# Attention, routing and expert phases put into one engine block, with semaphore waits in place of the barrier, and the low-part weight splits rescheduled

A Trainium2 kernel in raw Bass, reviewed for correctness before it was run.

## The reference

~~~python
import numpy as np
import jax
import jax.numpy as jnp
def _softmax(x, axis=-1):
    return jax.nn.softmax(x, axis=axis)
def _gelu(x):
    return jax.nn.gelu(x, approximate=True)
def _silu(x):
    return jax.nn.silu(x)
def _sigmoid(x):
    return jax.nn.sigmoid(x)
def _layernorm(x, axis=-1, eps=1e-05):
    m = jnp.mean(x, axis=axis, keepdims=True)
    v = jnp.var(x, axis=axis, keepdims=True)
    return (x - m) / jnp.sqrt(v + eps)
def _scatter_add(tgt, idx, src, axis=0):
    return tgt.at[idx].add(src)
def _segment_sum(src, seg, n):
    return jax.ops.segment_sum(src, seg, n)
kernel_name = 'mk_adaln_d1_jaxref_r8_5782fc'
def setup_inputs(seed: int=0):
    np.random.seed(seed)
    _w = jnp.asarray
    def _L0_attn_setup():
        import jax, jax.numpy as jnp
        import numpy as np
        EMBED_DIM = 256
        NUM_HEADS = 16
        HEAD_DIM = EMBED_DIM // NUM_HEADS
        WINDOW = 64
        CHUNK = WINDOW
        SCALE = 1.0 / float(np.sqrt(HEAD_DIM))
        def _sliding_window_attention(q, k, v):
            B, H, S, D = q.shape
            C = CHUNK
            nc = S // C
            qc = q.reshape(B, H, nc, C, D)
            kp = jnp.pad(k, ((0, 0), (0, 0), (C, 0), (0, 0))).reshape(B, H, nc + 1, C, D)
            vp = jnp.pad(v, ((0, 0), (0, 0), (C, 0), (0, 0))).reshape(B, H, nc + 1, C, D)
            kc = jnp.concatenate([kp[:, :, :-1], kp[:, :, 1:]], axis=-2)
            vc = jnp.concatenate([vp[:, :, :-1], vp[:, :, 1:]], axis=-2)
            qa = jnp.arange(C)
            ka = jnp.arange(2 * C)
            diff = C + qa[:, None] - ka[None, :]
            base = (diff >= 0) & (diff <= WINDOW)
            kv_pos = (jnp.arange(nc)[:, None] - 1) * C + ka[None, :]
            mask = base[None, :, :] & (kv_pos >= 0)[:, None, :]
            scores = jnp.einsum('bhncd,bhnkd->bhnck', qc, kc) * SCALE
            scores = jnp.where(mask[None, None], scores, -jnp.inf)
            attn = jax.nn.softmax(scores, axis=-1)
            out = jnp.einsum('bhnck,bhnkd->bhncd', attn, vc)
            return out.reshape(B, H, S, D)
        key = jax.random.key(seed)
        k1, k2, k3 = jax.random.split(key, 3)
        B, S, E = (2, 512, EMBED_DIM)
        x = jax.random.normal(k1, (B, S, E), dtype=jnp.float32)
        w_qkv = jax.random.normal(k2, (3 * E, E), dtype=jnp.float32) * (1.0 / np.sqrt(E))
        w_out = jax.random.normal(k3, (E, E), dtype=jnp.float32) * (1.0 / np.sqrt(E))
        return {'x': x, 'w_qkv': w_qkv, 'w_out': w_out}
    _L0_attn_in = _L0_attn_setup()
    def _L0_ffn_setup():
        import jax, jax.numpy as jnp
        import numpy as np
        from jax import lax
        H = 256
        I = 176
        E = 16
        K = 4
        ISH = 2 * I
        B, S = (4, 256)
        def _router(xf, rg_w, ru_w, extra_scale, extra_bias):
            g = xf @ rg_w.T
            u = xf @ ru_w.T
            scores = jnp.abs(u * jax.nn.silu(g))
            probs = jax.nn.softmax(scores.astype(jnp.float32), axis=-1)
            biased = probs + extra_bias[None, :]
            _, idx = lax.top_k(biased, K)
            orig = 1.0 + probs * extra_scale[None, :]
            w = jnp.take_along_axis(orig, idx, axis=1).astype(xf.dtype)
            return (w, idx)
        key = jax.random.key(seed)
        ks = jax.random.split(key, 12)
        sc = 0.02
        return {'x': jax.random.normal(ks[0], (B, S, H), dtype=jnp.float32), 'rg_w': jax.random.normal(ks[1], (E, H), dtype=jnp.float32) * sc, 'ru_w': jax.random.normal(ks[2], (E, H), dtype=jnp.float32) * sc, 'extra_scale': jnp.zeros((E,), dtype=jnp.float32), 'extra_bias': jnp.zeros((E,), dtype=jnp.float32), 'Wg': jax.random.normal(ks[3], (E, I, H), dtype=jnp.float32) * sc, 'Wu': jax.random.normal(ks[4], (E, I, H), dtype=jnp.float32) * sc, 'Wd': jax.random.normal(ks[5], (E, H, I), dtype=jnp.float32) * sc, 'Sg': jax.random.normal(ks[6], (ISH, H), dtype=jnp.float32) * sc, 'Su': jax.random.normal(ks[7], (ISH, H), dtype=jnp.float32) * sc, 'Sd': jax.random.normal(ks[8], (H, ISH), dtype=jnp.float32) * sc}
    _L0_ffn_in = _L0_ffn_setup()
    _L0_c = _w((lambda *s: np.random.randn(*s).astype(np.float32) * 0.05)(1, 256))
    _L0_wmod = _w((lambda *s: np.random.randn(*s).astype(np.float32) * 0.05)(256, 6 * 256) * 256 ** (-0.5))
    _d = {'L0_attn_x': _L0_attn_in['x'], 'L0_attn_w_qkv': _L0_attn_in['w_qkv'], 'L0_attn_w_out': _L0_attn_in['w_out'], 'L0_ffn_rg_w': _L0_ffn_in['rg_w'], 'L0_ffn_ru_w': _L0_ffn_in['ru_w'], 'L0_ffn_extra_scale': _L0_ffn_in['extra_scale'], 'L0_ffn_extra_bias': _L0_ffn_in['extra_bias'], 'L0_ffn_Wg': _L0_ffn_in['Wg'], 'L0_ffn_Wu': _L0_ffn_in['Wu'], 'L0_ffn_Wd': _L0_ffn_in['Wd'], 'L0_ffn_Sg': _L0_ffn_in['Sg'], 'L0_ffn_Su': _L0_ffn_in['Su'], 'L0_ffn_Sd': _L0_ffn_in['Sd'], 'L0_c': _L0_c, 'L0_wmod': _L0_wmod}
    _x0 = _d['L0_attn_x']
    _d['L0_attn_x'] = jax.random.normal(jax.random.fold_in(jax.random.key(seed), 1), (1, 2048, 256), dtype=_x0.dtype)
    del _x0
    return _d
def reference(L0_attn_x, L0_attn_w_qkv, L0_attn_w_out, L0_ffn_rg_w, L0_ffn_ru_w, L0_ffn_extra_scale, L0_ffn_extra_bias, L0_ffn_Wg, L0_ffn_Wu, L0_ffn_Wd, L0_ffn_Sg, L0_ffn_Su, L0_ffn_Sd, L0_c, L0_wmod):
    def _L0_attn_ref(x, w_qkv, w_out):
        import jax, jax.numpy as jnp
        import numpy as np
        EMBED_DIM = 256
        NUM_HEADS = 16
        HEAD_DIM = EMBED_DIM // NUM_HEADS
        WINDOW = 64
        CHUNK = WINDOW
        SCALE = 1.0 / float(np.sqrt(HEAD_DIM))
        def _sliding_window_attention(q, k, v):
            B, H, S, D = q.shape
            C = CHUNK
            nc = S // C
            qc = q.reshape(B, H, nc, C, D)
            kp = jnp.pad(k, ((0, 0), (0, 0), (C, 0), (0, 0))).reshape(B, H, nc + 1, C, D)
            vp = jnp.pad(v, ((0, 0), (0, 0), (C, 0), (0, 0))).reshape(B, H, nc + 1, C, D)
            kc = jnp.concatenate([kp[:, :, :-1], kp[:, :, 1:]], axis=-2)
            vc = jnp.concatenate([vp[:, :, :-1], vp[:, :, 1:]], axis=-2)
            qa = jnp.arange(C)
            ka = jnp.arange(2 * C)
            diff = C + qa[:, None] - ka[None, :]
            base = (diff >= 0) & (diff <= WINDOW)
            kv_pos = (jnp.arange(nc)[:, None] - 1) * C + ka[None, :]
            mask = base[None, :, :] & (kv_pos >= 0)[:, None, :]
            scores = jnp.einsum('bhncd,bhnkd->bhnck', qc, kc) * SCALE
            scores = jnp.where(mask[None, None], scores, -jnp.inf)
            attn = jax.nn.softmax(scores, axis=-1)
            out = jnp.einsum('bhnck,bhnkd->bhncd', attn, vc)
            return out.reshape(B, H, S, D)
        B, S, E = x.shape
        H, D = (NUM_HEADS, HEAD_DIM)
        qkv = x @ w_qkv.T
        qkv = qkv.reshape(B, S, 3, H, D).transpose(2, 0, 3, 1, 4)
        q, k, v = (qkv[0], qkv[1], qkv[2])
        o = _sliding_window_attention(q, k, v)
        o = o.transpose(0, 2, 1, 3).reshape(B, S, E)
        return o @ w_out.T
    def _L0_ffn_ref(x, rg_w, ru_w, extra_scale, extra_bias, Wg, Wu, Wd, Sg, Su, Sd):
        import jax, jax.numpy as jnp
        import numpy as np
        from jax import lax
        H = 256
        I = 176
        E = 16
        K = 4
        ISH = 2 * I
        B, S = (4, 256)
        def _router(xf, rg_w, ru_w, extra_scale, extra_bias):
            g = xf @ rg_w.T
            u = xf @ ru_w.T
            scores = jnp.abs(u * jax.nn.silu(g))
            probs = jax.nn.softmax(scores.astype(jnp.float32), axis=-1)
            biased = probs + extra_bias[None, :]
            _, idx = lax.top_k(biased, K)
            orig = 1.0 + probs * extra_scale[None, :]
            w = jnp.take_along_axis(orig, idx, axis=1).astype(xf.dtype)
            return (w, idx)
        shape = x.shape
        xf = x.reshape(-1, H)
        w, idx = _router(xf, rg_w, ru_w, extra_scale, extra_bias)
        coeff = jnp.einsum('tk,tke->te', w, jax.nn.one_hot(idx, E, dtype=w.dtype))
        def step(y, ew):
            wg, wu, wd, c = ew
            h = jax.nn.silu(xf @ wg.T) * (xf @ wu.T)
            return (y + h @ wd.T * c[:, None], None)
        y0 = jnp.zeros_like(xf)
        y, _ = lax.scan(step, y0, (Wg, Wu, Wd, coeff.T))
        z = jax.nn.silu(xf @ Sg.T) * (xf @ Su.T) @ Sd.T
        return (y + z).reshape(shape)
    x = L0_attn_x
    mod = (_silu(L0_c) @ L0_wmod).reshape(L0_c.shape[0], 6, 1, -1)
    sa, ca, ga, sb, cb, gb = (mod[:, 0], mod[:, 1], mod[:, 2], mod[:, 3], mod[:, 4], mod[:, 5])
    ga = (2 * (ga >= 0) - 1) * jnp.maximum(jnp.abs(ga), 0.25)
    gb = (2 * (gb >= 0) - 1) * jnp.maximum(jnp.abs(gb), 0.25)
    h = _layernorm(x, axis=-1) * (1 + ca) + sa
    x = x + ga * _L0_attn_ref(h, L0_attn_w_qkv, L0_attn_w_out)
    h = _layernorm(x, axis=-1) * (1 + cb) + sb
    x = x + gb * _L0_ffn_ref(h, L0_ffn_rg_w, L0_ffn_ru_w, L0_ffn_extra_scale, L0_ffn_extra_bias, L0_ffn_Wg, L0_ffn_Wu, L0_ffn_Wd, L0_ffn_Sg, L0_ffn_Su, L0_ffn_Sd)
    return x
_drawn_inputs = setup_inputs
def setup_inputs(seed=0):
    import zlib
    import numpy as np
    out = dict(_drawn_inputs(seed))
    spreads = {'L0_ffn_extra_scale': (0.0, 0.8), 'L0_ffn_extra_bias': (0.0, 0.8)}
    factors = {'L0_ffn_rg_w': 8.0,
     'L0_ffn_ru_w': 8.0,
     'L0_ffn_Wg': 8.0,
     'L0_ffn_Wu': 8.0,
     'L0_ffn_Wd': 8.0,
     'L0_ffn_Sg': 8.0,
     'L0_ffn_Su': 8.0,
     'L0_ffn_Sd': 8.0}
    for name, (base, spread) in spreads.items():
        noise = np.random.default_rng([zlib.crc32(name.encode()), seed]).standard_normal(out[name].shape)
        drawn = base * np.exp(spread * noise) if base else spread * noise
        out[name] = jnp.asarray(drawn.astype(out[name].dtype))
    for name, factor in factors.items():
        out[name] = (out[name] * factor).astype(out[name].dtype)
    return out
~~~

## The kernel before

This version passed the check below.

Parts that the change does not touch are left out, as marked.

~~~python
from contextlib import ExitStack
import concourse.bass as bass
from concourse import mybir
P = 128
S_LEN, D = 2048, 256
HEADS, DH = 16, 16
CH = 64
KD = D // P
TILES = S_LEN // P
GROUPS = TILES // 2
NE, TOPK, FI = 16, 4, 176
FH = FI // 2
SH_I = 2 * FI
SH_K = -(-SH_I // P)
EPS = 1e-5
SCALE = 1.0 / DH ** 0.5
BIG = 2.0 ** 100
HALF = 2 * DH
VALID = 3 * HALF
MASKS = 2 * (CH - 1)
WIN = 3 * CH
CAP = S_LEN + P
STEPS = (S_LEN * TOPK + NE * (P - 1)) // P
ONE_V = 2 * DH
VC = ONE_V + 1
WIDE = 3
UNROLL, HEAD, TAIL = 24, 18, 13
STEPS_RUN = HEAD + TAIL + -(-(STEPS - HEAD - TAIL) // UNROLL) * UNROLL
FIRST = NE // 2
W_GU, W_DN = KD * 2 * FI, 2 * D
TB_PAD, TB_COL = 2, 20
L1_OPS, L2_OPS = 16, 16
R_OPS, P_OPS, RP_OPS = 20, 4, 9
W_EXP = W_GU + W_DN
HW = D + 2 * NE
IDS = D + NE
HI_IN_TAIL, HI_AHEAD, LO_AHEAD = 11, 13, 5
LOW_STEPS = (0, 1, 3, 4, 5, 7, 8, 9, 11, 12, 13)
PLACES = TOPK * S_LEN
LD = 3 * 16
F32 = mybir.dt.float32
F32R = mybir.dt.float32r
U32 = mybir.dt.uint32
I32 = mybir.dt.int32
ALU = mybir.AluOpType
ACT = mybir.ActivationFunctionType
AX = mybir.AxisListType
def plain(eng):
    eng.nop(nofuse=True)
def each_tile(body):
    for n in range(TILES):
        body(n, n % 4, n // 2, n // 4)
def for_steps(eng, body, count):
    for s in range(HEAD):
        body(s, s, s // 4, s == 0, s == HEAD - 1)
    with eng.Fori(0, (count - HEAD - TAIL) // UNROLL) as j:
        for u in range(UNROLL):
            body(UNROLL * j + HEAD + u, (HEAD + u) % UNROLL, UNROLL // 4 * j + (HEAD + u) // 4, u == 0, u == UNROLL - 1)
# ... lines 59 to 101 left out
def split_hi(eng, T, e):
    eng.activation(T["gu_hi"][:, e, :], T["raw"][:, e, 0:W_GU], ACT.Copy).then_inc(T["w_hi2"], 1)
    eng.activation(T["dn_hi"][0:FH, e, :], T["raw"][0:FH, e, W_GU:W_EXP], ACT.Copy).then_inc(T["w_hi2"], 1)
def fill_up(nc, eng, A, T, low, high):
    for e in range(low, high):
        row = eng.value_load(T["pad_i"][0:1, e:e + 1])
        row = nc.s_assert_within(row, 0, NE * CAP, skip_runtime_bounds_check_because="a count of at most 2048 rows")
        eng.dma_start(T["xs_scr"][bass.ds(row, P), :], A["pads"][e * P:(e + 1) * P, :]).then_inc(T["pad_st"], 16)
def load_raw(eng, A, T, low, high, loaded):
    at = slice(low, high)
    eng.dma_start(T["raw"][:, at, 0:W_GU], A["egu"][:, at].rearrange("p e k x -> p e (k x)")).then_inc(loaded, 16)
    eng.dma_start(T["raw"][0:FH, at, W_GU:W_EXP], A["ed"][:, at].rearrange("p e k x -> p e (k x)")).then_inc(loaded, 16)
def project_qkv(nc, A, T, ctx, own):
    def sb(name, shape, dt=F32):
        return ctx.enter_context(nc.sbuf_tensor(name, shape, dt))
    def pb(name, shape):
        return ctx.enter_context(nc.psum_tensor(name, shape, F32))
    def sem(name):
        return own.enter_context(nc.semaphore(name))
# ... lines 121 to 158 left out
    TH = [pb(f"TH{i}", [P, 512]) for i in range(2)]
    QB = [pb(f"QB{i}", [P, 512]) for i in range(4)]
    VB = [pb(f"VB{i}", [P, 512]) for i in range(2)]
# ... lines 162 to 172 left out
    T.update(valid_set=valid_set, k_ld=k_ld, e_ld=e_ld, z_st=z_st, cst=cst, mod_cp=mod_cp, wo_lo=wo_lo, qk_lo=qk_lo, qk_st=qk_st,
             q0_ld=q0_ld, k0_ld=k0_ld, k1_ld=k1_ld, v_mm=v_mm, v_ev=v_ev)
    block = T["block"]
    x_t = A["x"].rearrange("(c n q) d -> n c q d", c=2, n=TILES)
    def for_groups(eng, body):
        for g in range(GROUPS):
            body(g, g % 2, g // 2)
    @block.sync
    def _(eng):
        eng.dma_start(c_in[:, :], A["c"]).then_inc(c_ld, 16)
# ... lines 183 to 221 left out
        for_groups(eng, group)
    @block.scalar
    def _(eng):
        for j, w in enumerate(("wq", "wk", "wv", "wo")):
# ... lines 226 to 256 left out
        def group(g, u, i):
# ... lines 258 to 266 left out
            if g == GROUPS - 1:
# ... lines 268 to 270 left out
                for c in range(2):
                    eng.activation(T["Q2"][0][:, :, c, :], T["QC"][:, :, 0, :], ACT.Copy,
                                   scale=T["half"][0:VALID + 1, c:c + 1]).then_inc(T["q_spread"], 1)
            for j in range(2):
                eng.wait_ge(v_mm, 2 * g + j + 1)
# ... lines 276 to 281 left out
        for_groups(eng, group)
    @block.gpsimd
    def _(eng):
        for i in range(2):
# ... lines 286 to 318 left out
        for_groups(eng, group)
    @block.vector
    def _(eng):
        def f(ap):
# ... lines 323 to 405 left out
        for_groups(eng, group)
    @block.tensor
    def _(eng):
        def modulation(b, bank):
# ... lines 410 to 462 left out
def attention_and_routing(nc, A, T, ctx, own):
    def sb(name, shape, dt=F32):
        return ctx.enter_context(nc.sbuf_tensor(name, shape, dt))
    def pb(name, shape):
        return ctx.enter_context(nc.psum_tensor(name, shape, F32))
    def sem(name):
        return own.enter_context(nc.semaphore(name))
# ... lines 470 to 502 left out
    msum = sb("msum", [P, 2, 2, NE], F32R)
    tab = sb("tab", [P, 8, NE])
    tab2 = sb("tab2", [P, 2, NE, NE])
    col = sb("col", [P, 8])
    entry_c = sb("entry_c", [P, 2])
    h2, slot_u, disp = T["h2"], T["slot_u"], T["disp"]
    count, steps_c, pad_i, step_i = T["count"], T["steps_c"], T["pad_i"], T["step_i"]
    X, Y = pb("X", [P, 512]), pb("Y", [P, 512])
    SB = [pb(f"SB{i}", [P, 512]) for i in range(2)]
    TB = [pb(f"TB{i}", [P, 512]) for i in range(2)]
    O = pb("O", [P, 2, 512])
    first, xres_ld = sem("first"), sems("xres_ld", 4)
    q_ld, keys_ld, q_spread, kv_zero = sem("q_ld"), sems("keys_ld", 2), T["q_spread"], sem("kv_zero")
    s_mm, s_red, mt_mm, mt_cp = sem("s_mm"), sem("s_red"), sem("mt_mm"), sem("mt_cp")
    mm_ld = sems("mm_ld", 2)
    st_mm, exp_done, pv_mm, nrm = sem("st_mm"), sem("exp_done"), sem("pv_mm"), sem("nrm")
    to_mm, oT_hi, oT_lo, out_mm, res_done = sem("to_mm"), sem("oT_hi"), sem("oT_lo"), sem("out_mm"), sem("res_done")
    ln2_dve, ln2_act, ln2_mod, h2_ready = [sem(x) for x in ("ln2_dve", "ln2_act", "ln2_mod", "h2_ready")]
    th2_mm, h2T_hi, h2T_lo = sem("th2_mm"), sem("h2T_hi"), sem("h2T_lo")
    x1_st, h2_st = sems("x1_st", 4), sems("h2_st", 2)
    r_mm, r_act, r_dve, r_pool, rank_mm, p_dve = [sem(x) for x in ("r_mm", "r_act", "r_dve", "r_pool", "rank_mm", "p_dve")]
    cnt_mm, cnt_cp, tb, col_mm, step_tab = [sem(x) for x in ("cnt_mm", "cnt_cp", "tb", "col_mm", "step_tab")]
    block = T["block"]
    x_t = A["x"].rearrange("(c n q) d -> n c q d", c=2, n=TILES)
    LAST, PAIRS = TILES - 1, TILES // 2
    def slots(p):
        return slice(4, 6) if p == PAIRS - 1 else slice(2 * (p % 2), 2 * (p % 2) + 2)
    def modulate(eng, p, sent):
        eng.wait_ge(ln2_act, 2 * p + 2)
        if runs(p, 1):
            eng.wait_ge(h2_ready, p)
        eng.tensor_tensor(h2t[:, :, :], xn2[:, :, :], mod[:, 3:4, :].broadcast_to([P, 2, D]), ALU.mult).then_inc(ln2_mod, 1)
        eng.wait_ge(ln2_mod, p + 1)
        if sent is not None:
            eng.wait_ge(h2_st[p % 2], 32 * sent + 32)
            for j in range(2):
                eng.wait_ge(disp[2 * (p % 2) + j], 16 * TOPK * sent + 16)
        eng.tensor_tensor(h2[:, slots(p), 0:D], h2t[:, :, :], mod[:, 2:3, :].broadcast_to([P, 2, D]), ALU.add).then_inc(h2_ready, 1)
    def weights(eng, g, n):
        par = g % 2
        c = Chain(eng, r_pool, RP_OPS * g + RP_OPS)
        k_of = [onehot[:, par, :, k, :] for k in range(TOPK)]
# ... lines 545 to 555 left out
        assert c.k == RP_OPS
    @block.sync
    def _(eng):
        for t in range(4):
            eng.nop(nofuse=True).then_inc(x1_st[t], 32)
        for u in range(2):
            eng.nop(nofuse=True).then_inc(h2_st[u], 32)
# ... lines 563 to 575 left out
        def keep_x1(n, t):
            eng.wait_ge(res_done, n + 1)
            plain(eng)
            for c in range(2):
                r = c * (S_LEN // 2) + n * CH
                eng.dma_start(T["x1_scr"][r:r + CH, :], x1[c * CH:(c + 1) * CH, t, :]).then_inc(x1_st[t], 16)
        def keep_h2(p, u):
            eng.wait_ge(h2_ready, p + 1)
# ... lines 584 to 588 left out
        def queries_in(g):
            eng.wait_ge(q_spread, 4 * g)
            if not isinstance(g, int):
                plain(eng)
# ... lines 593 to 600 left out
        def tile(n, t, e, i):
# ... lines 602 to 617 left out
            if isinstance(n, int) and n < 4:
                for x in range(FIRST // 4 * n, FIRST // 4 * (n + 1)):
                    eng.dma_start(T["raw"][:, x, 0:W_GU], A["egu"][:, x].rearrange("p k x -> p (k x)")).then_inc(T["w_first"], 16)
                    eng.dma_start(T["raw"][0:FH, x, W_GU:W_EXP], A["ed"][:, x].rearrange("p k x -> p (k x)")).then_inc(T["w_first"], 16)
        each_tile(tile)
        keep_x1(LAST, 3)
        keep_h2(PAIRS - 1, 1)
        eng.wait_ge(tb, TB_PAD)
        fill_up(nc, eng, A, T, 0, 11)
        for t in range(4):
            eng.wait_ge(x1_st[t], 32 * (TILES // 4) + 32)
            if t < 2:
                eng.wait_ge(h2_st[t], 32 * (PAIRS // 2) + 32)
                eng.wait_ge(disp[t], 16 * TOPK * (TILES // 4) + 16)
    @block.scalar
    def _(eng):
        def max_out(n, e, p2):
# ... lines 635 to 659 left out
        def spread(n, t, c, count):
            if count is not None:
                eng.wait_ge(q_ld, LD * count)
            if runs(n, 4):
                eng.wait_ge(st_mm, 4 * n - 12)
            eng.activation(Q2[t][:, :, c, :], QC[:, :, t % 2, :], ACT.Copy, scale=half[0:VALID + 1, c:c + 1]).then_inc(q_spread, 1)
        def exps(n, q):
            eng.wait_ge(st_mm, 4 * n + q + 1)
# ... lines 668 to 702 left out
        eng.wait_ge(pv_mm, 4 * TILES)
        load_raw(eng, A, T, FIRST, FIRST + 4, T["w_rest"])
        load_raw(eng, A, T, FIRST + 4, NE - 1, T["w_rest"])
        router_exp(PAIRS - 2, 0)
        normalise_x1(PAIRS - 1, 1)
        router_exp(PAIRS - 2, 1)
        eng.wait_ge(T["w_first"], 32 * FIRST)
        split_hi(eng, T, 0)
        h2_hi(PAIRS - 1)
# ... lines 712 to 716 left out
        for e in range(4, FIRST):
            split_hi(eng, T, e)
        eng.wait_ge(tb, TB_PAD)
        fill_up(nc, eng, A, T, 11, NE)
        eng.wait_ge(T["w_rest"], 64)
        for e in range(FIRST, HI_IN_TAIL):
            split_hi(eng, T, e)
    @block.gpsimd
    def _(eng):
        eng.nop(nofuse=True).then_inc(r_pool, RP_OPS)
# ... lines 727 to 759 left out
        for g in (PAIRS - 2, PAIRS - 1):
            for j in range(2):
                dispatch(g, j)
    @block.vector
    def _(eng):
        def f(ap):
# ... lines 766 to 787 left out
        def residual(m, tm, im, p):
            eng.wait_ge(out_mm, m + 1)
            eng.wait_ge(xres_ld[tm], 32 * im + 32)
            if runs(m, 4):
                eng.wait_ge(x1_st[tm], 32 * im + 32)
                eng.wait_ge(ln2_act, 2 * p - 1)
            eng.tensor_tensor(x1[:, tm, :], Y[:, 0:D], x_res[:, tm, :], ALU.add).then_inc(res_done, 1)
# ... lines 795 to 874 left out
        def steps_table():
            c = Chain(eng, tb, 0)
            n_t, cum, before, shift, pads = [tab[:, i, :] for i in range(5)]
            part, nothing, j128 = steps_c[:, 0:1], steps_c[:, 1:2], steps_c[:, 2:2 + NE]
            e_row, e_cap = iota_e[:, 0, :], iota_e[:, 1, :]
            def over(ap, outer):
                return (ap.unsqueeze(2) if outer else ap.unsqueeze(1)).broadcast_to([P, NE, NE])
            eng.wait_ge(cnt_cp, 1)
            eng.wait_ge(T["z_st"], 32)
            c.mark(eng.tensor_tensor(pads, e_cap, count[:, :], ALU.add)).wait()
# ... lines 885 to 904 left out
            assert c.k == TB_COL
            eng.wait_ge(col_mm, 1)
            eng.tensor_copy(step_i[:, :, :], TB[1][0:1, 0:2 * P].rearrange("p (a x) -> p a x", a=2)).then_inc(step_tab, 1)
        eng.memset(msum[:, 0, 0, :].bitcast(F32), 0.0).then_inc(first, 1)
        for q in range(4):
# ... lines 910 to 961 left out
        place(PAIRS - 1)
        eng.wait_ge(cnt_mm, 1)
        eng.tensor_copy(count[:, :], TB[0][:, 0:NE]).then_inc(cnt_cp, 1)
        steps_table()
    @block.tensor
    def _(eng):
        def keys(par, head, j):
# ... lines 969 to 1031 left out
        eng.nop(nofuse=True).then_inc(rank_mm, 1)
        eng.wait_ge(q_spread, 2)
        eng.wait_ge(T["cst"], 9)
        eng.wait_ge(T["k0_ld"], 2 * LD)
# ... lines 1036 to 1038 left out
        transpose_max(0, 0)
        eng.wait_ge(q_spread, 4)
        scores(1, 1, 0)
        scores(1, 1, 1)
        def tile(n, t, e, i):
# ... lines 1044 to 1084 left out
            if runs(n, 0, TILES - 3):
                eng.wait_ge(q_spread, 2 * n + 6)
                if n == 0:
                    eng.wait_ge(T["k1_ld"], 2 * LD)
# ... lines 1089 to 1107 left out
        ranks(PAIRS - 1, 1, SB[1])
        eng.matmul(TB[0][:, 0:NE], tri[:, 1, :], msum[:, 0, 0, :], start=True, stop=True).then_inc(cnt_mm, 1)
        eng.wait_ge(tb, TB_COL)
        for a in range(2):
            mm = eng.matmul(TB[1][0:1, a * P:(a + 1) * P], entry_c[:, a:a + 1], ident[:, :], start=True, stop=True)
        mm.then_inc(col_mm, 1)
def experts_and_output(nc, A, T, out, ctx, own):
    def sb(name, shape, dt=F32):
        return ctx.enter_context(nc.sbuf_tensor(name, shape, dt))
    def pb(name, shape):
        return ctx.enter_context(nc.psum_tensor(name, shape, F32))
    def sem(name):
        return own.enter_context(nc.semaphore(name))
# ... lines 1121 to 1124 left out
    NS = STEPS_RUN
    to_add, planes, gu_hi, dn_hi, w_hi2 = [T[x] for x in ("to_add", "planes", "gu_hi", "dn_hi", "w_hi2")]
    with ExitStack() as early:
        sgu_raw = early.enter_context(nc.sbuf_tensor("sgu_raw", [P, KD, 2, SH_I], F32))
        sdn_raw = early.enter_context(nc.sbuf_tensor("sdn_raw", [P, SH_K, D], F32))
# ... lines 1130 to 1137 left out
    g_act = sb("g_act", [P, 2, SH_I])
    h_act = sb("h_act", [P, 2, SH_K * P])
    aT = sb("aT", [P, 2, 2, SH_K, P], F32R)
    y_st = sb("y_st", [P, 2, D])
    XT = [pb(f"XT{i}", [P, 512]) for i in range(2)]
    GU = [pb(f"GU{i}", [P, 512]) for i in range(2)]
    HT = [pb(f"HT{i}", [P, 512]) for i in range(2)]
    YP = [pb(f"YP{i}", [P, 512]) for i in range(2)]
    sgu_ld, sdn_ld, w_last = sem("sgu_ld"), sem("sdn_ld"), sem("w_last")
    w_rest, pad_st = T["w_rest"], T["pad_st"]
    sh_hi, sh_lo, sdn_gb, h_zero = sem("sh_hi"), sem("sh_lo"), sem("sdn_gb"), sem("h_zero")
    gu_lo, dn_lo = sem("gu_lo"), sem("dn_lo")
    xs_ld = sems("xs_ld", 4)
    xt_mm, xT_hi2, xT_lo2 = sem("xt_mm"), sem("xT_hi2"), sem("xT_lo2")
    gu_mm, silu, gated = sem("gu_mm"), sem("silu"), sem("gated")
    ht_mm, aT_hi, aT_lo = sem("ht_mm"), sem("aT_hi"), sem("aT_lo")
    y_mm, y_out, picked = sem("y_mm"), sem("y_out"), sem("picked")
    sent = T["sent"]
    four_ld, add_ld, fold, z_fold = sems("four_ld", TILES // 2), sems("add_ld", 4), sem("fold"), sem("z_fold")
    z_late, final, o_out = sem("z_late"), sem("final"), sem("o_out")
    block = ctx.enter_context(nc.Block())
    def results(s8):
        return y_st[:, s8, :] if s8 < 2 else h2[:, s8 - 2, 0:D]
    def step_entry(eng, a, s, most):
        value = eng.value_load(step_i[0:1, a, bass.ds(s, 1)])
        return nc.s_assert_within(value, 0, most, skip_runtime_bounds_check_because="the table's entries are bounded where it is made")
    def gu_of(tensor, e, k):
        return tensor[:, bass.ds(e, 1), k * 2 * FI:(k + 1) * 2 * FI].rearrange("p o x -> p (o x)")
    def dn_of(tensor, e, k):
        at = W_GU if tensor is lo else 0
        return tensor[0:FH, bass.ds(e, 1), at + k * D:at + (k + 1) * D].rearrange("p o x -> p (o x)")
    def tile_of(scr, n):
        return scr.rearrange("(p n) d -> n p d", n=TILES)[n]
    KEPT = 2
    LOADED = (1, 0, 2, 3, 4, 5, 6, 7)
    def load_add(eng, q):
        at = slice(4 * q, 4 * q + 4)
        eng.dma_start(to_add[:, at, :], T["x1_scr"].rearrange("(p n) d -> p n d", p=P)[:, at, :]).then_inc(add_ld[q], 16)
    def load_planes(eng, g):
        at = slice(2 * g, 2 * g + 2)
        eng.dma_start(planes[:, at], ys[0:PLACES, :].rearrange("(p n k) d -> p n k d", p=P, k=TOPK)[:, at]).then_inc(four_ld[g], 16)
    @block.sync
    def _(eng):
        def load_h2(n):
            eng.wait_ge(xt_mm, NS + n - 3)
            if n < 4:
                eng.wait_ge(picked, NS + n - 3)
            t = (NS + n) % 4
            eng.dma_start(x_st[:, t, 0:D], tile_of(T["h2_scr"], n)).then_inc(xs_ld[t], 16)
        def load_x(s, t):
            if runs(s, 4):
                eng.wait_ge(xt_mm, s - 3)
                plain(eng)
                eng.wait_ge(picked, s - 3)
                plain(eng)
            row = step_entry(eng, 0, s, NE * CAP + 3 * P)
            eng.dma_start(x_st[:, t, :], xs[bass.ds(row, P), :]).then_inc(xs_ld[t], 16)
        eng.wait_ge(pad_st, 16 * NE)
        for t in range(4):
            eng.wait_ge(T["disp"][t], 16 * TOPK * (TILES // 4) + 16)
        for s in range(4):
            load_x(s, s)
        def step(s, r, i, first, last):
            if runs(s, 0, NS - 5):
                load_x(s + 4, r % 4)
            else:
                load_h2(s - (NS - 4))
        for_steps(eng, step, NS)
        def store_out(g):
            at = slice(2 * g, 2 * g + 2)
            eng.dma_start(out.rearrange("(p n) d -> p n d", p=P)[:, at, :], to_add[:, at, :]).then_inc(o_out, 16)
        eng.wait_ge(gu_mm, NS)
        load_add(eng, 0)
        for n in range(4, TILES):
            load_h2(n)
        for k, g in enumerate(LOADED):
            eng.wait_ge(final, k + 1)
            store_out(g)
        eng.wait_ge(o_out, 16 * (TILES // 2))
    @block.scalar
    def _(eng):
        def x_hi(w, p2):
# ... lines 1220 to 1222 left out
            eng.activation(xT[:, p2, 0, :, :], XT[p2][:, 0:D].rearrange("p (k x) -> p k x", k=KD), ACT.Copy).then_inc(xT_hi2, 1)
        def gate(w, p2, bank, width):
            eng.wait_ge(gu_mm, w + 1)
            if runs(w, 2):
                eng.wait_ge(gated, w - 1)
            eng.activation(g_act[:, p2, 0:width], bank[:, 0:width], ACT.Silu).then_inc(silu, 1)
        def a_hi(w, p2, rows, k):
            eng.wait_ge(ht_mm, w + 1)
            if runs(w, 2):
                eng.wait_ge(y_mm, w - 1)
            eng.activation(aT[0:rows, p2, 0, 0:k, :], HT[p2][0:rows, 0:k * P].rearrange("p (k x) -> p k x", k=k),
                           ACT.Copy).then_inc(aT_hi, 1)
        for e in range(HI_IN_TAIL, HI_AHEAD):
            split_hi(eng, T, e)
        x_hi(0, 0)
        x_hi(1, 1)
        def pick(s, r):
            entry = step_entry(eng, 1, s, NE - 1)
            eng.activation(coef[:, r:r + 1], x_st[:, r % 4, bass.ds(D + entry, 1)], ACT.Copy)
            eng.activation(ids_st[:, r:r + 1], x_st[:, r % 4, bass.ds(IDS + entry, 1)].bitcast(I32), ACT.Copy).then_inc(picked, 1)
        for s in range(2):
            pick(s, s)
        def step(s, r, i, first, last):
            p2 = r % 2
            gate(s, p2, GU[p2], FI)
            x_hi(s + 2, p2)
            if runs(s, 1):
                a_hi(s - 1, 1 - p2, FH, 2)
            if runs(s, 0, NS - 3):
                pick(s + 2, (r + 2) % UNROLL)
            if isinstance(s, int) and HI_AHEAD + s < NE:
                if HI_AHEAD + s == NE - 1:
                    eng.wait_ge(w_last, 32)
                split_hi(eng, T, HI_AHEAD + s)
            if isinstance(s, int) and NS - 4 <= s < NS - 2:
                k = s - (NS - 4)
                eng.wait_ge(sgu_ld, 16)
                eng.activation(sgu_hi[:, k, :, :], sgu_raw[:, k, :, :], ACT.Copy).then_inc(sh_hi, 1)
            if isinstance(s, int) and s == NS - 2:
                eng.wait_ge(sdn_gb, 1)
                eng.activation(sdn_hi[:, :, :], sdn_raw[:, :, :], ACT.Copy).then_inc(sh_hi, 1)
        for_steps(eng, step, NS)
        for n in range(TILES):
            p2 = (NS + n) % 2
            gate(NS + n, p2, GU[0], SH_I)
            if n < TILES - 2:
                x_hi(NS + n + 2, p2)
            if n == 0:
                a_hi(NS - 1, 1 - p2, FH, 2)
            else:
                a_hi(NS + n - 1, 1 - p2, P, SH_K)
        a_hi(NS + TILES - 1, (NS + TILES - 1) % 2, P, SH_K)
    @block.gpsimd
    def _(eng):
        def dn_low(e):
            eng.wait_ge(w_hi2, 2 * e + 2)
            eng.tensor_tensor(lo[0:FH, e, W_GU:W_EXP], raw[0:FH, e, W_GU:W_EXP],
                              dn_hi[0:FH, e, :].bitcast(F32), ALU.subtract).then_inc(dn_lo, 1)
        for e in range(3):
            dn_low(e)
        load_raw(eng, A, T, NE - 1, NE, w_last)
        eng.dma_start(sgu_raw[:, :, :, :], A["sgu"]).then_inc(sgu_ld, 16)
        eng.dma_start(sdn_raw[:, :, :], A["sd"]).then_inc(sdn_ld, 16)
        for e in range(3, FIRST):
            dn_low(e)
        for p in range(2):
            eng.wait_ge(sent[p], 32)
        def step(s, r, i, first, last):
            q = r // 2 % 2
            if r % 2 == 0 and runs(s, 4):
                eng.wait_ge(sent[q], 32 * i + 32)
                plain(eng)
            eng.wait_ge(y_out, s + 1)
            plain(eng)
            eng.indirect_dma_start(ys, bass.IndirectOffsetOnAxis(ap=ids_st[:, r:r + 1].bitcast(U32), axis=0), results(r % 8),
                                   None).then_inc(sent[q], 16)
            if isinstance(s, int) and FIRST + s < NE:
                dn_low(FIRST + s)
        for_steps(eng, step, NS)
        eng.wait_ge(y_mm, NS)
        for p in range(2):
# ... lines 1304 to 1309 left out
        for n in range(KEPT, TILES):
# ... lines 1311 to 1314 left out
            for a, b in ((planes[:, n, 0:2, :], planes[:, n, 2:4, :]), (planes[:, n, 0, :], planes[:, n, 1, :]),
# ... lines 1316 to 1319 left out
                k += 1
    @block.vector
    def _(eng):
        def x_lo(w, p2):
# ... lines 1324 to 1344 left out
            eng.wait_ge(add_ld[n // 4], 16)
            eng.tensor_tensor(to_add[:, n, :], YP[(NS + n) % 2][:, 0:D], to_add[:, n, :], ALU.add).then_inc(z_late, 1)
        def add_late(n):
            eng.wait_ge(y_mm, NS + n + 1)
            eng.wait_ge(fold, 3 * (n - KEPT) + 3)
            done = eng.tensor_tensor(to_add[:, n, :], YP[(NS + n) % 2][:, 0:D], planes[:, n, 0, :], ALU.add)
            done.then_inc(final if n % 2 else z_late, 1)
        def add_kept(k, g):
            at = slice(2 * g, 2 * g + 2)
            eng.wait_ge(four_ld[g], 16)
            eng.tensor_tensor(planes[:, at, 0:2, :], planes[:, at, 0:2, :], planes[:, at, 2:4, :], ALU.add).then_inc(z_fold, 1)
            eng.wait_ge(z_fold, 2 * k + 1)
            eng.tensor_tensor(planes[:, at, 0, :], planes[:, at, 0, :], planes[:, at, 1, :], ALU.add).then_inc(z_fold, 1)
            eng.wait_ge(z_fold, 2 * k + 2)
            eng.wait_ge(z_late, KEPT)
            eng.tensor_tensor(to_add[:, at, :], to_add[:, at, :], planes[:, at, 0, :], ALU.add).then_inc(final, 1)
        def gu_low(e):
            eng.wait_ge(w_hi2, 2 * e + 1)
            eng.tensor_tensor(lo[:, e, 0:W_GU], raw[:, e, 0:W_GU], gu_hi[:, e, :].bitcast(F32), ALU.subtract).then_inc(gu_lo, 1)
        eng.memset(h_act[:, :, SH_I:SH_K * P], 0.0).then_inc(h_zero, 1)
        for e in range(3):
            gu_low(e)
        x_lo(0, 0)
        x_lo(1, 1)
        for e in range(3, LO_AHEAD):
            gu_low(e)
        def step(s, r, i, first, last):
            p2 = r % 2
            gating(s, p2, GU[p2][:, FI:2 * FI], FI)
            x_lo(s + 2, p2)
            if runs(s, 2):
                y_gate(s - 2, (r - 2) % UNROLL, i if r % 4 >= 2 else i - 1)
            if runs(s, 1):
                a_lo(s - 1, 1 - p2, FH, 2)
            if isinstance(s, int) and s in LOW_STEPS:
                gu_low(LO_AHEAD + LOW_STEPS.index(s))
            if isinstance(s, int) and s == NS - 4:
                eng.wait_ge(sdn_ld, 16)
                eng.tensor_tensor(sdn_raw[:, :, :], sdn_raw[:, :, :],
                                  gb[:, :].unsqueeze(1).broadcast_to([P, SH_K, D]), ALU.mult).then_inc(sdn_gb, 1)
            if isinstance(s, int) and NS - 3 <= s < NS - 1:
                k = s - (NS - 3)
                eng.wait_ge(sh_hi, k + 1)
                eng.tensor_tensor(sgu_lo[:, k, :, :], sgu_raw[:, k, :, :], sgu_hi[:, k, :, :].bitcast(F32),
                                  ALU.subtract).then_inc(sh_lo, 1)
            if isinstance(s, int) and s == NS - 1:
# ... lines 1391 to 1413 left out
        add_late(TILES - 1)
    @block.tensor
    def _(eng):
        def transpose_x(w, t, count):
# ... lines 1418 to 1433 left out
            for u in range(2):
                mm = three(eng, GU[u][:, 0:SH_I], [x_pairs(p2, k) + (sgu_hi[:, k, u, :], sgu_lo[:, k, u, :]) for k in range(KD)])
            mm.then_inc(gu_mm, 1)
        def shared_down(w, p2):
            eng.wait_ge(aT_lo, w + 1)
            if w == NS:
                eng.wait_ge(sh_lo, KD + 1)
            three(eng, YP[p2][:, 0:D], [(aT[:, p2, 0, k, :], aT[:, p2, 1, k, :], sdn_hi[:, k, :], sdn_lo[:, k, :])
                                        for k in range(SH_K)]).then_inc(y_mm, 1)
        def gate_up(w, p2, e):
            eng.wait_ge(xT_lo2, w + 1)
            three(eng, GU[p2][:, 0:2 * FI],
                  [x_pairs(p2, k) + (gu_of(gu_hi, e, k), gu_of(lo, e, k)) for k in range(KD)]).then_inc(gu_mm, 1)
        def down(w, p2, e):
            eng.wait_ge(aT_lo, w + 1)
            three(eng, YP[p2][:, 0:D],
                  [(aT[0:FH, p2, 0, k, :], aT[0:FH, p2, 1, k, :], dn_of(dn_hi, e, k), dn_of(lo, e, k))
                   for k in range(2)]).then_inc(y_mm, 1)
        def load_entry(s):
            return step_entry(eng, 1, s, NE - 1)
        transpose_x(0, 0, 1)
        transpose_x(1, 1, 1)
        entry = {}
        def step(s, r, i, first, last):
            w, p2, t = s, r % 2, r % 4
            if isinstance(s, int) and s < NE:
                eng.wait_ge(gu_lo, s + 1)
            if first:
                entry.clear()
                entry[0] = load_entry(s)
            k = len(entry) - 1
            gate_up(w, p2, entry[k])
            before = entry[k - 2] if k >= 2 else load_entry(s - 2) if runs(s, 2) else None
            if not last:
                entry[k + 1] = load_entry(s + 1)
            transpose_x(w + 2, (t + 2) % 4, i + (2 if t >= 2 else 1))
            if isinstance(s, int) and 2 <= s < NE + 2:
                eng.wait_ge(dn_lo, s - 1)
            if runs(s, 2):
                down(w - 2, p2, before)
            if runs(s, 1):
# ... lines 1475 to 1485 left out
            if n == 0:
                transpose_a(w - 1, 1 - p2, FH, 2)
            else:
                transpose_a(w - 1, 1 - p2, P, SH_K)
        transpose_a(NS + TILES - 1, p2, P, SH_K)
        for w in (NS + TILES - 2, NS + TILES - 1):
            shared_down(w, w % 2)
def program(nc, A, out):
    with ExitStack() as keep:
        T = {}
        for name, shape in (("q_scr", (GROUPS, 2, 2, 2, P, P)), ("k_scr", (GROUPS, 2, 2, 2, P, WIN)),
                            ("x1_scr", (S_LEN, D)), ("h2_scr", (S_LEN, D)), ("xs_scr", (NE * CAP + 4 * P, HW)),
                            ("ys_scr", (PLACES + (NE + 4) * P, D))):
            T[name] = nc.dram_tensor(name, shape, F32).ap()
        for name, shape, dt in (("ident", [P, P], F32), ("iota_e", [P, 2, NE], F32), ("gb", [P, D], F32), ("count", [P, NE], F32),
                                ("h2", [P, 6, HW], F32), ("ids", [P, TILES], F32),
                                ("steps_c", [P, 2 + NE], F32), ("pad_i", [P, NE], I32), ("step_i", [1, 2, P], I32),
                                ("slot_u", [P, 2, 2, TOPK], U32)):
            T[name] = keep.enter_context(nc.sbuf_tensor(name, shape, dt))
        T["disp"] = [keep.enter_context(nc.semaphore(f"disp{t}")) for t in range(4)]
        for name in ("w_first", "w_rest", "pad_st", "w_hi2", "q_spread"):
            T[name] = keep.enter_context(nc.semaphore(name))
        T["sent"] = [keep.enter_context(nc.semaphore(f"sent{p}")) for p in range(2)]
        with ExitStack() as last_use:
            T["to_add"] = last_use.enter_context(nc.sbuf_tensor("to_add", [P, TILES, D], F32))
        for name, shape in (("gu_hi", [P, NE, W_GU]), ("dn_hi", [P, NE, W_DN])):
            T[name] = keep.enter_context(nc.sbuf_tensor(name, shape, F32R))
        gu_place, dn_place = [T[x][:, :, :].rearrange("p e x -> p (e x)") for x in ("gu_hi", "dn_hi")]
        rows, q_size, k_size = VALID + 1, HEADS * 2 * CH, HEADS * WIN
        T["Q2"] = [gu_place[0:rows, i * q_size:(i + 1) * q_size].rearrange("p (h c x) -> p h c x", h=HEADS, c=2) for i in (3, 0, 1, 2)]
        T["w_hl"] = gu_place[:, 0:KD * 6 * D].rearrange("p (k l x) -> p k l x", k=KD, l=2)
        at = KD * 6 * D
        T["hT"] = gu_place[:, at:at + 8 * KD * WIN].rearrange("p (b k l c x) -> p b k l c x", b=2, k=KD, l=2, c=2)
        at = 4 * q_size
        T["MM"] = [gu_place[0:MASKS + 1, at:at + HEADS * P]]
        at = at + HEADS * P
        T["wo_hl"] = gu_place[:, at:at + KD * 2 * D].rearrange("p (k l x) -> p k l x", k=KD, l=2)
        T["K2"] = [dn_place[0:rows, i * k_size:(i + 1) * k_size].rearrange("p (h x) -> p h x", h=HEADS) for i in range(2)]
        T["QC"] = dn_place[0:rows, 2 * k_size:2 * k_size + q_size].rearrange("p (h j x) -> p h j x", h=HEADS, j=2)
        place = keep.enter_context(ExitStack())
        raw = place.enter_context(nc.sbuf_tensor("raw", [P, NE, W_EXP], F32))
        flat = raw[:, :, :].rearrange("p e x -> p (e x)")
        at_v, at_x1 = FIRST * W_EXP, FIRST * W_EXP + (TILES * HEADS + WIDE - 1) * VC
        T["raw"], T["lent"] = raw, flat[:, 0:at_v]
        T["VW"] = flat[:, at_v:at_x1].rearrange("p (h x) -> p h x", x=VC)
        T["x1"] = flat[:, at_x1:at_x1 + 4 * D].rearrange("p (t d) -> p t d", t=4)
        with ExitStack() as shared:
            for name, shape, dt in (("mod", [P, 4, D], F32), ("esc", [P, 2, NE], F32),
                                    ("mask_key", [MASKS + 1, P], F32R), ("mask_qry", [MASKS, P], F32R),
                                    ("tri", [P, 2, P], F32R), ("r_hl", [P, KD, 2, 2 * NE], F32R),
                                    ("half", [P, 2], F32)):
                T[name] = shared.enter_context(nc.sbuf_tensor(name, shape, dt))
            T["MM"].append(shared.enter_context(nc.sbuf_tensor("MM_1", [MASKS + 1, HEADS * P], F32R)))
            T["block"] = shared.enter_context(nc.Block())
            with ExitStack() as ctx:
                project_qkv(nc, A, T, ctx, keep)
            with ExitStack() as ctx:
                attention_and_routing(nc, A, T, ctx, keep)
        place.close()
        with ExitStack() as last_use:
            T["planes"] = last_use.enter_context(nc.sbuf_tensor("planes", [P, TILES, TOPK, D], F32))
        T["lo"] = keep.enter_context(nc.sbuf_tensor("lo", [P, NE, W_EXP], F32R))
        with ExitStack() as ctx:
            experts_and_output(nc, A, T, out, ctx, keep)
def constants():
    import numpy as np
    q, r = np.arange(CH), np.arange(CH - 1)
    masks = np.zeros((MASKS + 1, 2, P), np.float32)
    masks[r, 0, r] = 1
    masks[CH - 1 + r, 0, CH + 1 + r] = 1
    masks[MASKS, 0, :] = 1
    hidden = np.concatenate([q[None, :] > r[:, None], q[None, :] <= r[:, None]], 0)
    masks[:MASKS, 1, :] = np.where(np.concatenate([hidden, hidden], 1), -BIG, 0.0)
    tris = np.zeros((P, 2, P), np.float32)
# ... lines 1560 to 1565 left out
    steps = np.concatenate([w, NE * CAP + P * (w % 4), np.tile(P * e, (P, 1))], 1)
# ... lines 1567 to 1593 left out
def kernel(**inputs):
# ... lines 1595 to 1599 left out
    A = {name[3:]: nc.dram_tensor(name, a.shape, mybir.dt.from_np(a.dtype), kind="ExternalInput").ap()
         for name, a in arrays.items()}
    out = nc.dram_tensor("out_x", (S_LEN, D), F32, kind="ExternalOutput").ap()
# ... lines 1603 to 1606 left out
~~~

## The change

The change removes the all-engine boundary between the attention/routing phase and the expert phase by opening a single block for the whole program. Each engine can then start its expert preparation as soon as its own attention work is done. Waits on `step_tab`, `cnt_cp` and `x1_st` stand in for the boundary where memory or the step table passes from one phase to the other. Vector now makes ten low parts of the gate/up weights before the first step and spreads the remaining six over even steps.

~~~diff
--- before.py
+++ after.py
@@ -33,10 +33,10 @@
 R_OPS, P_OPS, RP_OPS = 20, 4, 9
 W_EXP = W_GU + W_DN
 HW = D + 2 * NE
 IDS = D + NE
-HI_IN_TAIL, HI_AHEAD, LO_AHEAD = 11, 13, 5
-LOW_STEPS = (0, 1, 3, 4, 5, 7, 8, 9, 11, 12, 13)
+HI_IN_TAIL, HI_AHEAD, LO_AHEAD = 11, 13, 10
+LOW_STEPS = (0, 2, 4, 6, 8, 10)
 PLACES = TOPK * S_LEN
 LD = 3 * 16
 F32 = mybir.dt.float32
 F32R = mybir.dt.float32r
@@ -519,10 +519,12 @@
     to_mm, oT_hi, oT_lo, out_mm, res_done = sem("to_mm"), sem("oT_hi"), sem("oT_lo"), sem("out_mm"), sem("res_done")
     ln2_dve, ln2_act, ln2_mod, h2_ready = [sem(x) for x in ("ln2_dve", "ln2_act", "ln2_mod", "h2_ready")]
     th2_mm, h2T_hi, h2T_lo = sem("th2_mm"), sem("h2T_hi"), sem("h2T_lo")
     x1_st, h2_st = sems("x1_st", 4), sems("h2_st", 2)
+    T["x1_st"] = x1_st
     r_mm, r_act, r_dve, r_pool, rank_mm, p_dve = [sem(x) for x in ("r_mm", "r_act", "r_dve", "r_pool", "rank_mm", "p_dve")]
-    cnt_mm, cnt_cp, tb, col_mm, step_tab = [sem(x) for x in ("cnt_mm", "cnt_cp", "tb", "col_mm", "step_tab")]
+    cnt_mm, tb, col_mm = [sem(x) for x in ("cnt_mm", "tb", "col_mm")]
+    cnt_cp, step_tab = T["cnt_cp"], T["step_tab"]
     block = T["block"]
     x_t = A["x"].rearrange("(c n q) d -> n c q d", c=2, n=TILES)
     LAST, PAIRS = TILES - 1, TILES // 2
     def slots(p):
@@ -1154,9 +1156,9 @@
     y_mm, y_out, picked = sem("y_mm"), sem("y_out"), sem("picked")
     sent = T["sent"]
     four_ld, add_ld, fold, z_fold = sems("four_ld", TILES // 2), sems("add_ld", 4), sem("fold"), sem("z_fold")
     z_late, final, o_out = sem("z_late"), sem("final"), sem("o_out")
-    block = ctx.enter_context(nc.Block())
+    block = T["block"]
     def results(s8):
         return y_st[:, s8, :] if s8 < 2 else h2[:, s8 - 2, 0:D]
     def step_entry(eng, a, s, most):
         value = eng.value_load(step_i[0:1, a, bass.ds(s, 1)])
@@ -1191,8 +1193,9 @@
                 eng.wait_ge(picked, s - 3)
                 plain(eng)
             row = step_entry(eng, 0, s, NE * CAP + 3 * P)
             eng.dma_start(x_st[:, t, :], xs[bass.ds(row, P), :]).then_inc(xs_ld[t], 16)
+        eng.wait_ge(T["step_tab"], 1)
         eng.wait_ge(pad_st, 16 * NE)
         for t in range(4):
             eng.wait_ge(T["disp"][t], 16 * TOPK * (TILES // 4) + 16)
         for s in range(4):
@@ -1239,8 +1242,9 @@
         def pick(s, r):
             entry = step_entry(eng, 1, s, NE - 1)
             eng.activation(coef[:, r:r + 1], x_st[:, r % 4, bass.ds(D + entry, 1)], ACT.Copy)
             eng.activation(ids_st[:, r:r + 1], x_st[:, r % 4, bass.ds(IDS + entry, 1)].bitcast(I32), ACT.Copy).then_inc(picked, 1)
+        eng.wait_ge(T["step_tab"], 1)
         for s in range(2):
             pick(s, s)
         def step(s, r, i, first, last):
             p2 = r % 2
@@ -1279,8 +1283,11 @@
             eng.tensor_tensor(lo[0:FH, e, W_GU:W_EXP], raw[0:FH, e, W_GU:W_EXP],
                               dn_hi[0:FH, e, :].bitcast(F32), ALU.subtract).then_inc(dn_lo, 1)
         for e in range(3):
             dn_low(e)
+        eng.wait_ge(T["cnt_cp"], 1)
+        for t in range(4):
+            eng.wait_ge(T["x1_st"][t], 32 * (TILES // 4) + 32)
         load_raw(eng, A, T, NE - 1, NE, w_last)
         eng.dma_start(sgu_raw[:, :, :, :], A["sgu"]).then_inc(sgu_ld, 16)
         eng.dma_start(sdn_raw[:, :, :], A["sd"]).then_inc(sdn_ld, 16)
         for e in range(3, FIRST):
@@ -1361,14 +1368,12 @@
         def gu_low(e):
             eng.wait_ge(w_hi2, 2 * e + 1)
             eng.tensor_tensor(lo[:, e, 0:W_GU], raw[:, e, 0:W_GU], gu_hi[:, e, :].bitcast(F32), ALU.subtract).then_inc(gu_lo, 1)
         eng.memset(h_act[:, :, SH_I:SH_K * P], 0.0).then_inc(h_zero, 1)
-        for e in range(3):
+        for e in range(LO_AHEAD):
             gu_low(e)
         x_lo(0, 0)
         x_lo(1, 1)
-        for e in range(3, LO_AHEAD):
-            gu_low(e)
         def step(s, r, i, first, last):
             p2 = r % 2
             gating(s, p2, GU[p2][:, FI:2 * FI], FI)
             x_lo(s + 2, p2)
@@ -1450,8 +1455,9 @@
                   [(aT[0:FH, p2, 0, k, :], aT[0:FH, p2, 1, k, :], dn_of(dn_hi, e, k), dn_of(lo, e, k))
                    for k in range(2)]).then_inc(y_mm, 1)
         def load_entry(s):
             return step_entry(eng, 1, s, NE - 1)
+        eng.wait_ge(T["step_tab"], 1)
         transpose_x(0, 0, 1)
         transpose_x(1, 1, 1)
         entry = {}
         def step(s, r, i, first, last):
@@ -1502,11 +1508,13 @@
                                 ("steps_c", [P, 2 + NE], F32), ("pad_i", [P, NE], I32), ("step_i", [1, 2, P], I32),
                                 ("slot_u", [P, 2, 2, TOPK], U32)):
             T[name] = keep.enter_context(nc.sbuf_tensor(name, shape, dt))
         T["disp"] = [keep.enter_context(nc.semaphore(f"disp{t}")) for t in range(4)]
-        for name in ("w_first", "w_rest", "pad_st", "w_hi2", "q_spread"):
+        for name in ("w_first", "w_rest", "pad_st", "w_hi2", "q_spread", "step_tab", "cnt_cp"):
             T[name] = keep.enter_context(nc.semaphore(name))
         T["sent"] = [keep.enter_context(nc.semaphore(f"sent{p}")) for p in range(2)]
+        whole = keep.enter_context(ExitStack())
+        T["block"] = whole.enter_context(nc.Block())
         with ExitStack() as last_use:
             T["to_add"] = last_use.enter_context(nc.sbuf_tensor("to_add", [P, TILES, D], F32))
         for name, shape in (("gu_hi", [P, NE, W_GU]), ("dn_hi", [P, NE, W_DN])):
             T[name] = keep.enter_context(nc.sbuf_tensor(name, shape, F32R))
@@ -1535,9 +1543,8 @@
                                     ("tri", [P, 2, P], F32R), ("r_hl", [P, KD, 2, 2 * NE], F32R),
                                     ("half", [P, 2], F32)):
                 T[name] = shared.enter_context(nc.sbuf_tensor(name, shape, dt))
             T["MM"].append(shared.enter_context(nc.sbuf_tensor("MM_1", [MASKS + 1, HEADS * P], F32R)))
-            T["block"] = shared.enter_context(nc.Block())
             with ExitStack() as ctx:
                 project_qkv(nc, A, T, ctx, keep)
             with ExitStack() as ctx:
                 attention_and_routing(nc, A, T, ctx, keep)
~~~

## The check

The check is the build for the chip, then a run in the instruction-level simulator with its race detector on. The run must end, and the outputs must be finite and agree with the reference within bounds. The ways it can end:

A. it passes
B. a data race: two accesses to the same memory (SBUF, PSUM or DRAM) that nothing orders, a PSUM bank conflict among them
C. a semaphore race: a wait that different increments can meet, or an increment or clear that is not ordered with a wait and can change what the wait sees
D. deadlock or hang: instructions wait on each other for ever, whether the build finds the cycle, the simulator stops, or the run times out
E. NaN or inf turns up in an output or on the way
F. wrong values: finite, but they differ from the reference by more than the check allows
G. a read of memory that was never written or still holds another tile's data, or an access out of bounds
H. the build refuses the kernel: no space, an operand or instruction that the hardware rules do not allow, or a check of the builder such as low-precision accumulation
I. the chip stops the program with an error

## The review, before the run

The risk is what the removed boundary used to order: SBUF and PSUM reused across the phases, and `step_i`.

**step_i.** Vector writes it in the copy that increments `step_tab`. Its readers through `step_entry` are sync, scalar and tensor. Each has `eng.wait_ge(T["step_tab"], 1)` before its first table load. Safe.

**PSUM.** The expert banks reuse all eight attention banks. Tensor waits for `step_tab` before `transpose_x(0, 0, 1)`. That increment comes from vector's last PSUM read (`TB[1]`). Scalar's last PSUM reads feed routing, the counts and the table. Safe.

**raw[15].** It starts at float 18240. `at_x1` is 9728 + 258·33 = 18242, so `x1` and two floats of `VW` lie in it. The new gpsimd waits precede `load_raw(eng, A, T, NE - 1, NE, w_last)`. `x1_st[t]` ends at 32 + 4·32 = 160, which is exactly the awaited value. `cnt_cp` follows the last `x1` normalisation, and `VW`'s readers finish earlier.

**sgu_raw and sdn_raw.** They take 5632 + 3072 = 8704 bytes after `lo`, where `mod`, `esc`, the masks, `tri`, `r_hl`, `half` and part of `MM_1` were. Those shared tensors total about 14984 bytes, so `tab`, `tab2`, `col` and `entry_c`, still live after `cnt_cp`, lie above. The last `tri` read is the `cnt_mm` matmul, which `cnt_cp` follows. Gpsimd's own `esc` reads precede its dispatches.

**x_st, xT, coef.** Sync loads `x_st` only after `step_tab`, all `pad_st` and all four `disp` semaphores. The other writes descend from those loads through `xs_ld` and `xt_mm`. Safe.

**h2 as result slots.** `results(s8)` first reuses `h2` at step 2. Sync still waits for `h2_st` and `disp` in program order before any `load_x`, and the `y_mm` chain carries this to vector.

**gu_hi and dn_hi over Q2, MM, K2, QC, wo_hl.** Scalar waits `pv_mm, 4 * TILES` before splitting any expert. Expert 11 covers floats 7744..8448 and expert 12 covers 8448..9152, which is the `Q2` tail and `MM[0]`. Their last readers are the scores, which precede `pv_mm`. `wo_hl` starts at 10240, inside expert 14, which is split only at step 1.

**lo over raw.** `gu_low(e)` waits for `2 * e + 1` and `dn_low(e)` for `2 * e + 2` on `w_hi2`. Scalar increments it in expert order.

**Schedule.** 10 + 6 = 16 gate/up low parts. Tensor step 10 needs count 11, made at vector step 0. Steps 11 to 15 need counts made at vector steps 2, 4, 6, 8 and 10. Expert 15 needs scalar step 2 and `w_last`. The ten early ones need `w_hi2` ≥ 19, which scalar reaches in its attention tail. No cycle.

**Startup cycle.** Scalar's `x_hi(0, 0)` waits on tensor, which waits on sync, which waits on `pad_st`. Scalar issues its share of `fill_up` earlier. Gpsimd's new waits need only vector's `cnt_cp` and sync's stores.

**DRAM.** `x1_scr`, `h2_scr` and dispatched rows keep their waits in sync's stream. `z_st` is waited on by vector before `step_tab`.

**Builder.** Semaphores were already all held in `keep`, so the count does not grow. Those that the phases allocate are now released before the block closes, and nothing allocates after them. The `Fori` comes in the last body of each engine.

**Least trust.** `eng.memset(h_act[:, :, SH_I:SH_K * P], 0.0)` now follows `steps_table()` directly. It writes into old attention memory with no wait on `disp` or `r_pool`. If gpsimd's last `weights` pass reads `onehot` there and vector does not depend on that pass, this is a race. An estimated layout puts the two 128-byte pieces about 15 to 17 KB into the attention tensors, while the routing tensors appear near the end, around 22 KB or later. The hidden allocations leave some doubt, but a hit looks unlikely.

Arithmetic and layouts are unchanged.

Chances: A 0.70, B 0.13, C 0.03, D 0.03, E 0.01, F 0.03, G 0.02, H 0.04, I 0.01.
Forecast: A

## The result

The version passed the check.

## An earlier try

An earlier version of this change failed with a data race:

~~~text
RaceCondition: Single-core race (core 0)
WRITE(raw) without proper synchronization with prior op READ(raw) that updates x1_st2 to 144, but this WRITE only waited on x1_st2 >= 128. Both are SDMA packets (numbered per (queue, engine) ring, over the whole run, in the order their producers registered them): prior is packets on HWDGE queue of SP (qSPDynamicHW) engines 0,1,2,3,4,5,6,7,8,9,10,11,12,13,14,15 (#237 on engine 0); current is packets on SWDGE queue 0 (qPoolDynamic) engines 0,1,2,3,4,5,6,7,8,9,10,11,12,13,14,15 (#72 on engine 0): different DMA queues, and nothing but a waited semaphore orders packets across queues. Remedy: wait t [cut]
Prior Instruction I-1722 :  SP DMACopy out=[dt.float32@x1_scr_set+229376:[[256, 64], [1, 256]]] in=[dt.float32@raw_set+18754:[[19456, 64], [1, 256]]] queue=qSPDynamicHW mode=Copy oob_is_err=True cce_op=AluOpType.bypass single_packet=False ant_dge_precooked=False  update:S[x1_st2]+=16
[cut]
~~~

From that version to this one:

~~~diff
--- before.py
+++ after.py
@@ -514,18 +514,19 @@
     first, xres_ld = sem("first"), sems("xres_ld", 4)
     q_ld, keys_ld, q_spread, kv_zero = sem("q_ld"), sems("keys_ld", 2), T["q_spread"], sem("kv_zero")
     s_mm, s_red, mt_mm, mt_cp = sem("s_mm"), sem("s_red"), sem("mt_mm"), sem("mt_cp")
     mm_ld = sems("mm_ld", 2)
     st_mm, exp_done, pv_mm, nrm = sem("st_mm"), sem("exp_done"), sem("pv_mm"), sem("nrm")
     to_mm, oT_hi, oT_lo, out_mm, res_done = sem("to_mm"), sem("oT_hi"), sem("oT_lo"), sem("out_mm"), sem("res_done")
     ln2_dve, ln2_act, ln2_mod, h2_ready = [sem(x) for x in ("ln2_dve", "ln2_act", "ln2_mod", "h2_ready")]
     th2_mm, h2T_hi, h2T_lo = sem("th2_mm"), sem("h2T_hi"), sem("h2T_lo")
     x1_st, h2_st = sems("x1_st", 4), sems("h2_st", 2)
+    T["x1_st"] = x1_st
     r_mm, r_act, r_dve, r_pool, rank_mm, p_dve = [sem(x) for x in ("r_mm", "r_act", "r_dve", "r_pool", "rank_mm", "p_dve")]
     cnt_mm, tb, col_mm = [sem(x) for x in ("cnt_mm", "tb", "col_mm")]
     cnt_cp, step_tab = T["cnt_cp"], T["step_tab"]
     block = T["block"]
     x_t = A["x"].rearrange("(c n q) d -> n c q d", c=2, n=TILES)
     LAST, PAIRS = TILES - 1, TILES // 2
     def slots(p):
         return slice(4, 6) if p == PAIRS - 1 else slice(2 * (p % 2), 2 * (p % 2) + 2)
     def modulate(eng, p, sent):
@@ -1278,18 +1279,20 @@
     @block.gpsimd
     def _(eng):
         def dn_low(e):
             eng.wait_ge(w_hi2, 2 * e + 2)
             eng.tensor_tensor(lo[0:FH, e, W_GU:W_EXP], raw[0:FH, e, W_GU:W_EXP],
                               dn_hi[0:FH, e, :].bitcast(F32), ALU.subtract).then_inc(dn_lo, 1)
         for e in range(3):
             dn_low(e)
         eng.wait_ge(T["cnt_cp"], 1)
+        for t in range(4):
+            eng.wait_ge(T["x1_st"][t], 32 * (TILES // 4) + 32)
         load_raw(eng, A, T, NE - 1, NE, w_last)
         eng.dma_start(sgu_raw[:, :, :, :], A["sgu"]).then_inc(sgu_ld, 16)
         eng.dma_start(sdn_raw[:, :, :], A["sd"]).then_inc(sdn_ld, 16)
         for e in range(3, FIRST):
             dn_low(e)
         for p in range(2):
             eng.wait_ge(sent[p], 32)
         def step(s, r, i, first, last):
             q = r // 2 % 2
~~~

## Which parts matter

Each of these was run through the same check:

- the change without its part at lines 523 to 1158 (from `r_mm, r_act, r_dve, r_pool, rank_mm, p_dve = [sem(x) for x in ("r_mm",`) of the kernel before: was refused by the build ("AssertionError: semaphore name "cnt_cp" already allocated /   line 1608, in kernel: program(nc, A, out) /   line 1548, in program: attention_and_routing(nc, A, T, ctx, keep)")
- the change without its part at lines 1195 to 1243 (from `eng.wait_ge(pad_st, 16 * NE)`) of the kernel before: failed with a data race ("RaceCondition: Single-core race (core 0) / READ(step_i) without proper synchronization with prior op WRITE(step_i) which is DVE instruction #730, but this READ is only synchronized with DVE instructions through #711. / Prior Instruction I-3929 : DVE TensorCopy wait:S[col_mm]>=1 out=[dt.int32@step_i_set:[[256, 1], [1, 256]]] in=[dt.float32@TB1_set:[[512, 1], [1, 256]]]  update:S[step_tab]++1")
- the change without its part at lines 1283 to 1365 (from `load_raw(eng, A, T, NE - 1, NE, w_last)`) of the kernel before: failed with a data race ("RaceCondition: Single-core race (core 0) / WRITE(raw) without proper synchronization with prior op READ(raw) that updates x1_st2 to 144, but this WRITE only waited on x1_st2 >= 128. Both are SDMA packets (numbered per (queue, engine) ring, over the whole run, in the order their producers registered them): prior is packets on HWDGE queue of SP (qSPDynamicHW) engines 0,1,2,3,4,5,6,7,8,9,10,11,12,13,14,15 (#237 on engine 0); current is packets on SWDGE queue 0 (qPoolDynamic) engines 0,1,2,3,4,5,6,7,8,9,10,11,12,13,14,15 (#72 on engine 0): different DMA queu")

## Why

With one block for the whole program, ordering between the two phases comes only from program order on each engine and from semaphores. The printed code shows four places where this matters.

**`raw[15]` under `x1`.** `raw` holds 19456 floats per partition. Expert 15 starts at 15 · 1216 = 18240, and `x1` starts at `at_x1` = 18242. So gpsimd's `load_raw(eng, A, T, NE - 1, NE, w_last)` overwrites `x1`, whose last readers include sync's stores to `x1_scr`.

The tool message fixes the spot. Its source, offset 18754, is `x1` slot 2. Its destination, 229376 / 256 = row 896, is tile 14, first half. That store takes `x1_st2` to 144.

The new loop waits for `32 * (TILES // 4) + 32` = 160. That is the opening 32 plus four tiles of two 16-count stores, so it is the semaphore's full total and both halves have landed.

The earlier try had only `eng.wait_ge(T["cnt_cp"], 1)` at this place and raced. Vector's copy to `count` follows vector's wait in `residual`, which for tile 14 asks only for 32 · 3 + 32 = 128. That store has its own semaphore, and `cnt_cp` does not imply it.

**`step_i`.** Vector's copy that increments `step_tab` writes it. With the part holding the sync and scalar waits left out, a read was ordered only through DVE #711, while the write is #730.

The gap of 19 fits `tb` at `TB_PAD` = 2: 18 more table operations up to `TB_COL` = 20, then the copy. This takes each table mark as one DVE instruction. On that count the order left in that run came from the wait before `fill_up`, which is too early for `step_i`.

That run removed both waits together, and the text does not name the reader's engine. Whether each wait is needed alone is not run. Leaving out tensor's own wait is also not run.

**`cnt_cp`.** The run without gpsimd's waits dropped `cnt_cp` and `x1_st` together, its span of lines 1283 to 1365 also taking in the changed head of vector's `gu_low` loop, and reported the same 128 against 144. Some other path, probably `w_hi2` through `dn_low`, already supplied 128.

So no run shows what the `cnt_cp` wait adds. Its likely use is the loads of `sgu_raw` and `sdn_raw`, which by allocation order appear to land on `mod`, `tri` and their neighbours. The last `tri` read shown is the matmul that increments `cnt_mm`, and vector waits on that before the copy that increments `cnt_cp`. Leaving out `cnt_cp` alone is not run.

**Low parts of the weights.** `LO_AHEAD` = 10 plus six entries of `LOW_STEPS` gives 16. Tensor's `eng.wait_ge(gu_lo, s + 1)` is covered in advance for steps 0 to 9. Steps 10 to 15 need the parts made at vector steps 0, 2, 4, 6, 8 and 10, always earlier ones.

The ten early parts need `w_hi2` up to 19. Scalar reaches that in its attention tail, where it splits the experts below `HI_IN_TAIL` = 11. One entry missing from `LOW_STEPS` would leave tensor waiting on a count that never comes (not run).

**Semaphores.** `cnt_cp` and `step_tab` are now allocated in `program`, and the old allocations had to go. Keeping them is refused with "semaphore name "cnt_cp" already allocated".

Left-out lines hide much of the attention phase. For its remaining buffers, and for the PSUM banks used again, the clean run of the race detector is the main evidence.

## On a chip

The pass does not show how much time the earlier start saves on a chip; nothing shown measures it. On DMA order the DMA skill page supports the design: only a full semaphore count means that all data landed, and 160 is the total of every increment `x1_st[t]` receives.

## The review in hindsight

The forecast was right. The deciding step was the `raw[15]` paragraph: it placed `x1` inside expert 15 from 18240 and 18242, and found that `x1_st[t]` "ends at 32 + 4·32 = 160, which is exactly the awaited value". The earlier try failed on one of the stores that this count covers.

The `step_i` paragraph was also right to ask for a wait ahead of the first table load on each reading engine. The run without the sync and scalar waits confirms that at least one of the two is needed.

The schedule count of 10 + 6 and the step by step match for experts 10 to 15 settled the gate/up low-part waits from printed lines.

The place given least trust, the `h_act` memset, produced no race in the passing run. The review treated it as a doubt with an estimated layout, which is fair given the hidden allocations. The PSUM sentence about scalar's last reads leans on lines that are not printed; the passing run agrees with it.

## What to carry to other kernels

When a boundary between two phases is removed, list every buffer of the new phase by address and find each old reader and writer beneath it, DMAs included. A compute engine's later semaphore does not by itself cover a DMA that still reads the same bytes: unless that engine waited for the DMA, directly or through a chain of waits, a DMA on another queue that overwrites them needs a wait that covers it, such as one on the DMA's own semaphore, up to the total of the increments issued on it by then. A table read by several engines needs an ordering path from its last write to each engine's first read; a wait on an earlier stage of making it, such as `tb` at `TB_PAD`, is not enough.
